# A change to a kernel

A Trainium2 kernel in raw Bass. Each change is traced through the code before it is run; then its result is given, and at the end why.

## The inputs

From the reference program:

~~~python
kernel_name = 'mk_adj_resnorm_d2_adj_r2_be4c98'
~~~

The reference program's inputs, by name, type and shape:

~~~text
x: float32 [64, 128, 512]
adj: float32 [128, 128]
L0_gnn_bias: float32 [128]
L1_gnn_W_lang: float32 [512, 512]
L1_gnn_W_grav: float32 [512, 512]
L1_gnn_W_V: float32 [512, 512]
L1_gnn_W_O: float32 [512, 512]
L1_gnn_gate_logit: float32 []
L1_gnn_log_sigma: float32 []
~~~

## The kernel

This version passes the check below. Parts that the changes do not touch are left out, as marked.

~~~python
import math
from contextlib import ExitStack
import concourse.bass as bass
from concourse import mybir
F32 = mybir.dt.float32
F16 = mybir.dt.float16
BF16 = mybir.dt.bfloat16
I32 = mybir.dt.int32
ALU = mybir.AluOpType
ACT = mybir.ActivationFunctionType
AX = mybir.AxisListType
P = 128
EXPONENT = 0x7F800000
def wait(eng, sem, value):
    if not isinstance(value, int) or value > 0:
        eng.wait_ge(sem, value)
def build(nc, x, adj, bias, wlT, wgT, wv, woT, gate, log_sigma, out):
    B, L, NODES = x.shape
    assert L == P and NODES % P == 0
    KB = NODES // P
    GB = 4
    NG = B // GB
    K_NEAR = max(int(NODES * 0.3), 1)
    ROUNDS = 1
    FIRST_GUESS, COUNTS, TARGET = 0.525, 3, K_NEAR - 4.0
    STEP = 1.0 / (0.3476 * (NODES - 1))
    CB = 4
    NC = B // CB
    LG = P // CB
    CL = L // LG
    SLOTS = 6
    assert NG % 2 == 0 and NG >= 4 and NC % 2 == 0 and NC > SLOTS + 2
    N4 = GB * P
    X_HAT = 2.0 ** 12
    S_SCALE = 1.0 / (X_HAT * X_HAT * B)
    X_UP, W_UP, A_UP, H_UP, K_UP = 2.0 ** 13, 2.0 ** 14, 2.0 ** 12, 1.0, 2.0 ** 14
    XW_DOWN, U_DOWN, VO_DOWN, V_DOWN = 2.0 ** -17, 2.0 ** -8, 2.0 ** -22, 2.0 ** -8
    M_DOWN, HALF_DOWN = 2.0 ** -16, 2.0 ** -6
    ALPHA = 1.0 / (X_UP * W_UP * XW_DOWN * A_UP)
    Z_UNIT = 1.0 / (H_UP * W_UP) / math.sqrt(M_DOWN * U_DOWN)
    BETA = 1.0 / (H_UP * W_UP * W_UP * VO_DOWN * W_UP * V_DOWN * K_UP)
    TAKEN, SELF, PAD, ABOVE = -1e30, -2e30, -3e30, 1e20
    NORM_EPS, LN_EPS, ROW_EPS = 1e-12, 1e-5, 1e-8
    x_chunk = x.rearrange("(c b) (g l) n -> c (b g) l n", b=CB, g=LG)
    x_group = x.rearrange("(g b) l n -> g l b n", b=GB)
    out_group = out.rearrange("(g b) l n -> g l b n", b=GB)
    with ExitStack() as ctx:
        def sb(name, shape, dt=F32):
            return ctx.enter_context(nc.sbuf_tensor(name, shape, dt))
        def sem(name):
            return ctx.enter_context(nc.semaphore(name))
        bank01 = [ctx.enter_context(nc.psum_tensor(f"bank{i}", [P, 512], F32)) for i in range(2)]
        pair23 = ctx.enter_context(nc.psum_tensor("pair23", [P, 2, 512], F32))
        bank = bank01 + [pair23[:, i, :] for i in range(2)]
        bank += [ctx.enter_context(nc.psum_tensor(f"bank{i}", [P, 512], F32)) for i in range(4, 8)]
# ... lines 56 to 59 left out
        ident_up = sb("ident_up", [P, P], F16)
        rn_dram = nc.dram_tensor("rn_dram", [P, GB], F32, kind="Internal").ap()
        item_of = sb("item_of", [P, CB])
        sqn = sb("sqn", [P, KB, CB])
        rinv = sb("rinv", [P, KB, CB])
        rinv_rep = sb("rinv_rep", [P, KB, P])
        self_mark = sb("self_mark", [P, P])
        mask = sb("mask", [P, P])
# ... lines 68 to 74 left out
        chunk_max = sb("chunk_max", [P, NC])
        magn = sb("magn", [P, 8])
# ... lines 77 to 92 left out
        cut = sb("cut", [P, 2, 8 * ROUNDS])
# ... lines 94 to 107 left out
        KIB = 1024
        arena = sb("arena", [P, 198 * KIB // 4])
        def at(start, free, dt=F32):
            size = (2 if dt == F16 else 4)
            n = 1
            for d in free:
                n *= d
            flat = arena[:, start // 4:(start + n * size) // 4]
            if dt == F16:
                flat = flat.bitcast(F16)
            if len(free) == 1:
                return flat
            names = "abcd"[:len(free)]
            spec = f"p ({' '.join(names)}) -> p {' '.join(names)}"
            return flat.rearrange(spec, **dict(zip(names, free)))
        TILES = B * L // P
        xn_h = at(0, [TILES, NODES], F16)
        xn_l = at(64 * KIB, [TILES, NODES], F16)
        xc = [at(k * KIB, [CL, NODES]) for k in (128, 136, 144, 152, 176, 184)]
        sq = [at(k * KIB, [CL // 2, NODES]) for k in (160, 164)]
        S = at(176 * KIB, [KB, NODES])
        work = at(184 * KIB, [KB, NODES + 8])
        ssum = [at((193 + 2 * i) * KIB - KIB // 2, [NODES]) for i in range(2)]
        w3_h = at(136 * KIB, [KB, NODES], F16)
        w3_l = at(140 * KIB, [KB, NODES], F16)
        UPPER = [d * KB - d * (d - 1) // 2 for d in range(KB)]
        BLOCKS = KB * (KB + 1) // 2
# ... lines 135 to 141 left out
        w_raw = [at(k * KIB, [KB, NODES]) for k in (160, 168, 128, 136)]
# ... lines 143 to 148 left out
        A = work[:, :, 0:NODES]
        squares = at(176 * KIB, [KB, NODES])
        squares2 = at(144 * KIB, [KB, NODES])
# ... lines 152 to 172 left out
        HALF = GB // 2
        TURNED = 16 * GB
# ... lines 175 to 202 left out
        x_loaded = [sem(f"x_loaded{i}") for i in range(SLOTS)]
        def three(pe, dst, ah, al, bh, bl, start, stop):
            pe.matmul(dst, ah, bh, start=start, stop=False)
            pe.matmul(dst, ah, bl, start=False, stop=False)
            return pe.matmul(dst, al, bh, start=False, stop=stop)
        def per_item(c):
            return c.unsqueeze(2).broadcast_to([P, GB, P])
        def for_items(m):
            return m.unsqueeze(1).broadcast_to([P, GB, P])
        E_ORDER = list(reversed(range(KB)))
        block = ctx.enter_context(nc.Block())
        @block.sync
        def _(sp):
            for half in range(2):
                mine = slice(half * CL // 2, (half + 1) * CL // 2)
                sp.dma_start(xc[0][:, mine, :], x_chunk[0][:, mine, :]).then_inc(s["first_half"] if half == 0 else x_loaded[0], 16)
            for c in range(1, SLOTS):
                sp.dma_start(xc[c], x_chunk[c]).then_inc(x_loaded[c], 16)
            sp.dma_start(adj_sb[:], adj).then_inc(s["small_in"], 16)
            sp.dma_start(bias_c[:], bias).then_inc(s["small_in"], 16)
            sp.dma_start(gate_c[:], gate.broadcast_to([P, 1])).then_inc(s["small_in"], 16)
            sp.dma_start(ls_c[:], log_sigma.broadcast_to([P, 1])).then_inc(s["small_in"], 16)
            for c in range(SLOTS, NC):
                sp.wait_ge(s["xn_l_ready"], (c - SLOTS + 1) * CL)
                sp.dma_start(xc[c % SLOTS], x_chunk[c]).then_inc(x_loaded[c % SLOTS], 16)
            sp.dma_start(w_raw[1], wgT.rearrange("(k p) e -> p k e", p=P)).then_inc(s["w_in1"], 16)
            sp.wait_ge(s["ssum_ready"], NC)
            sp.dma_start(w_raw[0], wlT.rearrange("(k p) e -> p k e", p=P)).then_inc(s["w_in0"], 16)
            sp.wait_ge(s["xn_l_ready"], (NC - 3) * CL)
            sp.dma_start(w_raw[2], wv.rearrange("(k p) e -> p k e", p=P)).then_inc(s["w_in2"], 16)
            sp.wait_ge(s["xn_l_ready"], (NC - 2) * CL)
            sp.dma_start(w_raw[3], woT.rearrange("(k p) e -> p k e", p=P)).then_inc(s["w_in3"], 16)
            sp.wait_ge(s["w_l_ready"], 1)
            sp.dma_start(first_x, x_group[0]).then_inc(s["w_in2"], 16)
            sp.wait_ge(s["gram_ps"], 4)
            sp.dma_start(xg[0], x_group[0]).then_inc(s["x_in0"], 16)
# ... lines 239 to 266 left out
            def store(g):
                sp.wait_ge(s["o_ready"], g * GB + GB)
                sp.dma_start(out_group[g], y2).then_inc(s["stored"], 16)
# ... lines 270 to 280 left out
            for b in range(GB):
                if b < HALF:
                    sp.wait_ge(s["o_first"], b + 1)
                else:
                    sp.wait_ge(s["o_ready"], (NG - 1) * GB + (b - HALF + 1))
                sp.dma_start(out_group[NG - 1][:, b, :], y2[:, b, :]).then_inc(s["stored"], 16)
            sp.wait_ge(s["stored"], 16 * (NG - 1 + GB))
        @block.gpsimd
        def _(pool):
            cs = s["const_steps"]
            pool.memset(ident[:], 0.0).then_inc(cs, 1)
            pool.memset(item_of[:], 1.0).then_inc(cs, 1)
            pool.memset(ones[:], 1.0).then_inc(cs, 1)
            pool.memset(ident_up[:], 0.0).then_inc(cs, 1)
            pool.memset(self_mark[:], 0.0).then_inc(cs, 1)
            pool.memset(magn[:], 1.0).then_inc(cs, 1)
            pool.memset(ident_neg, 0.0).then_inc(cs, 1)
            pool.memset(eps_c[:], LN_EPS).then_inc(cs, 1)
            pool.wait_ge(cs, 8)
            pool.affine_select(out=ident[:], in_=ident[:], compare_op=ALU.not_equal, fill=1.0, base=0,
                               pattern=[[-1, P]], channel_multiplier=1).then_inc(s["consts_made"], 1)
            pool.affine_select(out=self_mark[:], in_=self_mark[:], compare_op=ALU.not_equal, fill=SELF, base=0,
                               pattern=[[-1, P]], channel_multiplier=1).then_inc(s["consts_made"], 1)
            pool.iota(rank_i[:], [[1, 8 * ROUNDS]], channel_multiplier=0).then_inc(s["rank_made"], 1)
            pool.wait_ge(s["rank_made"], 1)
            pool.tensor_copy(rank[:], rank_i[:]).then_inc(s["rank_made"], 1)
            pool.affine_select(out=item_of[:], in_=item_of[:], compare_op=ALU.is_ge, fill=0.0, base=0,
                               pattern=[[-LG, CB]], channel_multiplier=1).then_inc(cs, 1)
            pool.wait_ge(cs, 9)
            pool.affine_select(out=item_of[:], in_=item_of[:], compare_op=ALU.is_ge, fill=0.0, base=LG - 1,
                               pattern=[[LG, CB]], channel_multiplier=-1).then_inc(s["consts_made"], 1)
            pool.affine_select(out=ident_up[:], in_=ident_up[:], compare_op=ALU.not_equal, fill=1.0 / HALF_DOWN,
                               base=0, pattern=[[-1, P]], channel_multiplier=1).then_inc(s["picks_made"], 1)
            pool.affine_select(out=ident_neg, in_=ident_neg, compare_op=ALU.not_equal, fill=-1.0, base=0,
                               pattern=[[-1, P]], channel_multiplier=1).then_inc(s["picks_made"], 1)
            for c in range(NC):
                if c == 2:
                    pool.wait_ge(s["small_in"], 64)
                    pool.affine_select(out=mask[:], in_=adj_sb[:], compare_op=ALU.not_equal, fill=0.0, base=0,
                                       pattern=[[-1, P]], channel_multiplier=1).then_inc(s["consts_made"], 1)
                for t in range(CL):
                    pool.wait_ge(s["xn_h_ready"], c * CL + t + 1)
                    pool.tensor_tensor(xn_l[:, c * CL + t, :], xc[c % SLOTS][:, t, :], xn_h[:, c * CL + t, :],
                                       ALU.subtract).then_inc(s["xn_l_ready"], 1)
            def low(dst, raw, hi, pieces, done):
                n = dst.shape[1]
                for i in range(pieces):
                    mine = slice(i * n // pieces, (i + 1) * n // pieces)
                    last = pool.tensor_tensor(dst[:, mine, :], raw[:, mine, :], hi[:, mine, :], ALU.subtract)
                last.then_inc(done, 1)
            def blocks(m):
                return m.rearrange("p k (c n) -> p (k c) n", n=P)
# ... lines 333 to 346 left out
            def low_h(g, slot, b):
                pool.wait_ge(s["hh_ready"], g * GB - GB + (b + 1))
                pool.tensor_tensor(h_l[:, b, :], h[slot][:, b, :], h_h[:, b, :], ALU.subtract).then_inc(s["hl_ready"], 1)
# ... lines 350 to 372 left out
        def _(pe):
            pe.wait_ge(s["consts_made"], 1)
            def keep_warm(n):
                for i in range(n):
                    pe.matmul(bank[4][:, 0:P], ones[:], ident[:], start=True, stop=True)
            keep_warm(16)
            pe.wait_ge(s["consts_made"], 3)
            pe.wait_ge(s["picks_made"], 2)
            def item_sums(c, slot):
                pe.wait_ge(s["ssum_ready"], c + 1)
                wait(pe, s["nrm_in"], c)
                for k in range(KB):
                    mm = pe.matmul(bank[7][:, k * CB:(k + 1) * CB], ssum[slot][:, k * P:(k + 1) * P], item_of[:],
                                   start=True, stop=True)
                mm.then_inc(s["nrm_ps"], 1)
            def spread(c, slot):
                pe.wait_ge(s["rinv_ready"], c + 1)
                wait(pe, s["xn_ready"], c * CL - CL)
                for k in range(KB):
                    mm = pe.transpose(bank[5 + slot][:, k * P:(k + 1) * P],
                                      rinv_rep[:, k, :], ident[:])
                mm.then_inc(s["spread_ps"], 1)
            def cross_product(r, xh, xl, start, stop):
                mine = slice(r * P, (r + 1) * P)
                pe.matmul(cross_ps[r], xh[:, mine], xl[:, mine], start=start, stop=stop, skip_group_check=True)
            def gram(c, rows, first=False, last=False, ts=range(CL)):
                for t in ts:
                    for r in rows:
                        o = bass.ds(c * CL + t, 1) if not isinstance(c, int) else slice(c * CL + t, c * CL + t + 1)
                        xh = xn_h[:, o, :].rearrange("p a n -> p (a n)")
                        xl = xn_l[:, o, :].rearrange("p a n -> p (a n)")
                        begin = first and t == 0
                        end = last and t == CL - 1
                        mine, right = slice(r * P, (r + 1) * P), slice((r + 1) * P, NODES)
                        if not begin or r == 0:
                            cross_product(r, xh, xl, start=(begin and r == 0), stop=(end and r == 0))
                        mm = pe.matmul(bank[r][:, 0:NODES - r * P], xh[:, mine], xh[:, r * P:], start=begin,
                                       stop=(end and r == KB - 1))
                        if begin and r:
                            cross_product(r, xh, xl, start=False, stop=False)
                        if r < KB - 1:
                            pe.matmul(bank[r][:, P:NODES - r * P], xh[:, mine], xl[:, right], start=False, stop=False)
                            mm = pe.matmul(bank[r][:, P:NODES - r * P], xl[:, mine], xh[:, right], start=False,
                                           stop=end)
                        if end:
                            mm.then_inc(s["gram_ps"], 1)
            def finish_diagonal(r):
                pe.wait_ge(s["cross_out"], r + 1)
                pe.matmul(bank[r][:, 0:P], ident[:], cross[:, r, :], start=False, stop=False, skip_group_check=True)
                pe.matmul(bank[r][:, 0:P], cross[:, r, :], ident[:], start=False, stop=True,
                          skip_group_check=True).then_inc(s["gram_full"], 1)
            def turn(dst, i, j):
                return pe.transpose(dst, S[:, i, j * P:(j + 1) * P], ident[:])
            def rows_01(c, slot, t, first=False, last=False):
                pe.wait_ge(s["xn_l_ready"], c * CL + (t + 1))
                gram(c, (0, 1), first=first, last=last, ts=range(t, t + 1))
            item_sums(0, 0)
            keep_warm(9)
            spread(0, 0)
            item_sums(1, 1)
            keep_warm(4)
            rows_01(0, 0, 0, first=True)
            rows_01(0, 0, 1)
            spread(1, 1)
            item_sums(2, 0)
            rows_01(0, 0, 2)
            rows_01(0, 0, 3)
            rows_01(1, 1, 0)
            spread(2, 0)
            rows_01(1, 1, 1)
            item_sums(3, 1)
            rows_01(1, 1, 2)
            rows_01(1, 1, 3)
            with pe.Fori(0, (NC - 4) // 2) as j:
                for u in (2, 3):
                    c = j * 2 + u
                    spread(c + 1, (u + 1) % 2)
                    rows_01(c, u % 2, 0)
                    rows_01(c, u % 2, 1)
                    item_sums(c + 2, u % 2)
                    rows_01(c, u % 2, 2)
                    rows_01(c, u % 2, 3)
            for c in range(NC - 2, NC):
                if c + 1 < NC:
                    spread(c + 1, (c + 1) % 2)
                for t in range(CL):
                    rows_01(c, c % 2, t, last=(c == NC - 1))
            gram(0, range(2, KB), first=True, ts=range(0, 2))
            finish_diagonal(0)
            finish_diagonal(1)
# ... lines 463 to 476 left out
            for c in range(2, NC):
# ... lines 478 to 480 left out
                    gram(c, range(2, 3), last=True)
                    gram(c, range(3, KB), last=True)
                if c == 3:
                    pe.wait_ge(s["magn_ready"], 4)
                    pe.wait_ge(s["magn_x"], 2)
                    pe.transpose(bank[4][0:8, 0:P], magn[:], ident[:]).then_inc(s["magn_all_ready"], 1)
                if c == 5:
                    pe.wait_ge(s["roots_made"], 2)
# ... lines 489 to 522 left out
            OUT_OF_ROW = [2, 4, 6, 7]
# ... lines 524 to 751 left out
        def _(act):
            act.preload_act_table_set("sqrt_and_others")
            def square(c, half):
                if c == 0 and half == 0:
                    act.wait_ge(s["first_half"], 16)
                else:
                    act.wait_ge(x_loaded[c % SLOTS], 16 * (c // SLOTS + 1))
                if c == 0 and half == 1:
                    act.activation(pair23[:, 0, :], xc[0][:, 2, :], ACT.Square).then_inc(s["first_half"], 1)
                    act.activation(pair23[:, 1, :], xc[0][:, 3, :], ACT.Square).then_inc(s["sq_ready"], 1)
                elif half == 0:
                    wait(act, s["ssum_ready"], c - 1)
                    act.activation(sq[c % 2], xc[c % SLOTS][:, 0:CL // 2, :], ACT.Square).then_inc(s["sq_ready"], 1)
                else:
                    wait(act, s["ssum_ready"], c)
                    act.activation(pair23[:], xc[c % SLOTS][:, CL // 2:, :], ACT.Square).then_inc(s["sq_ready"], 1)
            def root(c):
                act.wait_ge(s["nrm_in"], c + 1)
                act.activation(sqn[:], sqn[:], ACT.Sqrt).then_inc(s["nrm_ready"], 1)
            def repeat(c):
                act.wait_ge(s["rinv_made"], c + 1)
                wait(act, s["spread_ps"], c)
                act.activation(rinv_rep[:].rearrange("p k (b g) -> p (k b) g", b=CB),
                               rinv[:].rearrange("p k b -> p (k b)").unsqueeze(2).broadcast_to([P, KB * CB, LG]),
                               ACT.Copy).then_inc(s["rinv_ready"], 1)
            def high(c, ts):
                n = 1 if c < 2 else len(ts)
                for t in range(ts[0], ts[-1] + 1, n):
                    act.wait_ge(s["xn_ready"], c * CL + t + n)
                    act.activation(xn_h[:, c * CL + t:c * CL + t + n, :], xc[c % SLOTS][:, t:t + n, :],
                                   ACT.Copy).then_inc(s["xn_h_ready"], n)
# ... lines 783 to 789 left out
            high(0, range(0, CL // 2))
            square(2, 1)
            root(1)
            for c in range(1, NC):
                repeat(c)
                high(c - 1, range(CL // 2, CL))
                if c + 2 < NC:
                    square(c + 2, 0)
                    square(c + 2, 1)
                high(c, range(0, CL // 2))
                if c + 1 < NC:
                    root(c + 1)
            high(NC - 1, range(CL // 2, CL))
            def s_out(dst, src):
                act.activation(dst, src, ACT.Copy, scale=S_SCALE).then_inc(s["S_ready"], 1)
            def cross_out(r):
                act.wait_ge(s["gram_ps"], r + 1)
                act.wait_ge(s["spread_ps"], NC)
                act.activation(cross[:, r, :], cross_ps[r], ACT.Copy).then_inc(s["cross_out"], 1)
            act.wait_ge(s["consts_made"], 4)
            act.wait_ge(s["xn_l_ready"], (NC - SLOTS + 1) * CL)
            for n, i in enumerate((1, 0)):
                act.wait_ge(s[f"w_in{i}"], 16)
                wait(act, s["magn_ready"], n)
                act.activation(squares, w_raw[i], ACT.Square, accum_out=magn[:, i:i + 1]).then_inc(s["magn_ready"], 1)
            cross_out(0)
            cross_out(1)
            act.wait_ge(s["magn_ready"], 2)
            act.wait_ge(s["xn_l_ready"], NC * CL)
            act.wait_ge(s["gram_full"], 2)
            s_out(S[:, 0, :], bank[0][:])
            s_out(S[:, 1, P:], bank[1][:, 0:NODES - P])
            def deviation(pair):
                act.wait_ge(s["var_ready"], pair + 1)
                act.activation(guess[:, 3, :], guess[:, 3, :], ACT.Sqrt).then_inc(s["deviation_ready"], 1)
            def fill_out(dst, src, scale=1.0):
                act.activation(dst, src, ACT.Copy, scale=scale).then_inc(s["work_23_ready"], 1)
# ... lines 827 to 829 left out
                act.activation(dst, src, ACT.Copy).then_inc(s["S_ready"], 1)
            fill_out(work[:, 2, 0:2 * P], bank[5][:, 0:2 * P])
            fill_out(work[:, 3, 0:2 * P], bank[6][:, 0:2 * P])
            act.wait_ge(s["w_in2"], 16)
            act.wait_ge(s["magn_x"], 2)
            act.activation(squares2, w_raw[2], ACT.Square, accum_out=magn[:, 2:3]).then_inc(s["magn_ready"], 1)
            deviation(0)
            act.wait_ge(s["magn_ready"], 3)
            act.activation(squares2[:, 0, 0:P], adj_sb[:], ACT.Square,
                           accum_out=magn[:, 4:5]).then_inc(s["magn_ready"], 1)
            act.wait_ge(s["scale_steps"], 2)
            act.activation(magn_top[:], magn_top[:], ACT.Sqrt).then_inc(s["roots_made"], 1)
            act.wait_ge(s["roots_made"], 1)
            act.activation(magn_diag[:], ident[0:8, 0:8], ACT.Copy, scale=magn_top[:]).then_inc(s["roots_made"], 1)
# ... lines 844 to 888 left out
            def turned_high(i, j):
                act.wait_ge(s["wn_ps"], (1 - i) * KB + j + 1)
                act.activation(wn_h[i][:, j, :], bank[4 + j % 2][:], ACT.Copy).then_inc(s["wn_h_ready"], 1)
            def turned_low(i, j):
                act.wait_ge(s["wn_rest"], (1 - i) * KB + j + 1)
                act.activation(wn_l[i][:, j, :], bank[4 + j % 2][:], ACT.Copy).then_inc(s["wn_out"], 1)
# ... lines 895 to 903 left out
            def upper_high(i):
                act.wait_ge(s["u_out"], (2 - i) * (2 * KB - 1))
                act.activation(u_h[i], u_raw[i], ACT.Copy).then_inc(s["w_h_ready"], 1)
# ... lines 907 to 942 left out
            def x_biased(items):
                act.activation(xg[0][:, items, :], xg[0][:, items, :], ACT.Identity,
                               bias=bias_c[:]).then_inc(s["x_biased"], 1)
# ... lines 946 to 958 left out
            def an_high(i):
                act.wait_ge(s["an_f"], i + 1)
                act.activation(an_h[:, i, :], A[:, i, :], ACT.Copy).then_inc(s["an_h_ready"], 1)
# ... lines 962 to 987 left out
            def half_high(g, i, src, ready, done):
                act.wait_ge(ready, g + 1)
                act.activation(half_h[i], src, ACT.Copy, scale=HALF_DOWN).then_inc(done, 1)
            def v_high(g, b):
                act.wait_ge(s["v_ps"], g * GB + (b + 1))
                act.activation(v_h[:, b, :], bank[b][:], ACT.Copy, scale=V_DOWN).then_inc(s["v_h_ready"], 1)
# ... lines 994 to 1136 left out
        def _(dve):
            def sum_squares(c):
                low = sq[c % 2]
                if c == 0:
                    dve.wait_ge(s["sq_ready"], 1)
                    dve.tensor_tensor(low[:, 0, :], low[:, 0, :], low[:, 1, :], ALU.add).then_inc(s["half_summed"], 1)
                    dve.wait_ge(s["first_half"], 17)
                    dve.wait_ge(s["half_summed"], 1)
                    dve.tensor_tensor(low[:, 0, :], pair23[:, 0, :], low[:, 0, :],
                                      ALU.add).then_inc(s["half_summed"], 1)
                    dve.wait_ge(s["sq_ready"], 2)
                    dve.wait_ge(s["half_summed"], 2)
                    dve.tensor_tensor(ssum[0], pair23[:, 1, :], low[:, 0, :], ALU.add).then_inc(s["ssum_ready"], 1)
                    return
                dve.wait_ge(s["sq_ready"], 2 * c + 2)
                dve.tensor_tensor(low[:, 0, :], pair23[:, 0, :], low[:, 0, :], ALU.add).then_inc(s["half_summed"], 1)
                dve.tensor_tensor(pair23[:, 1, :], pair23[:, 1, :], low[:, 1, :], ALU.add).then_inc(s["half_summed"], 1)
                dve.wait_ge(s["half_summed"], 2 * c + 2)
                wait(dve, s["nrm_ps"], c - 1)
                dve.tensor_tensor(ssum[c % 2], pair23[:, 1, :], low[:, 0, :], ALU.add).then_inc(s["ssum_ready"], 1)
            def squared_norms(c):
                dve.wait_ge(s["nrm_ps"], c + 1)
                wait(dve, s["rinv_made"], c)
                dve.tensor_scalar(sqn[:].rearrange("p k b -> p (k b)"), bank[7][:, 0:KB * CB], NORM_EPS * NORM_EPS,
                                  0.0, ALU.max, ALU.max, accum_out=chunk_max[:, c:c + 1]).then_inc(s["nrm_in"], 1)
            def inverse_norms(c):
                dve.wait_ge(s["nrm_ready"], c + 1)
                wait(dve, s["rinv_ready"], c)
                dve.reciprocal(rinv[:], sqn[:]).then_inc(s["rinv_made"], 1)
            def normalise(c):
                dve.wait_ge(s["spread_ps"], c + 1)
                n = 1 if c < 2 else CL // 2
                for t in range(0, CL, n):
                    dve.scalar_tensor_tensor(xc[c % SLOTS][:, t:t + n, :], xc[c % SLOTS][:, t:t + n, :], X_HAT,
                                             bank[5 + c % 2][:].unsqueeze(1).broadcast_to([P, n, NODES]),
                                             ALU.mult, ALU.mult).then_inc(s["xn_ready"], n)
            sum_squares(0)
            squared_norms(0)
            inverse_norms(0)
            sum_squares(1)
            normalise(0)
            squared_norms(1)
            for c in range(1, NC):
                inverse_norms(c)
                if c + 1 < NC:
                    sum_squares(c + 1)
                normalise(c)
                if c + 1 < NC:
                    squared_norms(c + 1)
            dve.wait_ge(s["nrm_in"], NC)
            dve.tensor_reduce(magn[:, 5:6], chunk_max[:], AX.X, ALU.max).then_inc(s["magn_x"], 1)
            dve.wait_ge(s["xn_l_ready"], NC * CL)
            dve.memset(work[:, :, NODES:], PAD).then_inc(s["work_ready"], 1)
            dve.wait_ge(s["consts_made"], 4)
            dve.wait_ge(s["w_in3"], 16)
            dve.scalar_tensor_tensor(squares2, w_raw[3], 1.0, w_raw[3], ALU.mult, ALU.mult,
                                     accum_out=magn[:, 3:4]).then_inc(s["magn_x"], 1)
            def fill_work(r, done):
                dve.wait_ge(s["S_ready"], done)
                dve.tensor_copy(work[:, r, 0:NODES], S[:, r, :]).then_inc(s["work_ready"], 1)
                dve.wait_ge(s["work_ready"], 1 + 2 * r + 1)
                dve.tensor_tensor(work[:, r, r * P:(r + 1) * P], work[:, r, r * P:(r + 1) * P], self_mark[:],
                                  ALU.add).then_inc(s["work_ready"], 1)
            def x_low(g, slot, items):
# ... lines 1201 to 1204 left out
                if items[-1] == GB - 1:
                    low.then_inc(s["x_l_ready"], 1)
            def xw_low(g, first, items=range(GB)):
                for b in items:
                    dve.wait_ge(s["xw_h_ready"], g * GB + (b + 1))
# ... lines 1210 to 1212 left out
            MEAN, D, VAR, DEV, HIGH, NEED, LEFT, COUNT, PACE, T = range(10)
            C, U = T + COUNTS, T + 2 * COUNTS
# ... lines 1215 to 1454 left out
            def first_stats(g, b):
                dve.wait_ge(s["y_ready"], g * GB + (b + 1))
                dve.bn_stats(stats[:, b, :], y[:, b, :]).then_inc(s["stat1_steps"], 1)
# ... lines 1458 to 1484 left out
            def second_stats(g, b):
                dve.wait_ge(s["y2_ready"], g * GB + (b + 1))
                dve.bn_stats(stats2[:, b, :], y2[:, b, :]).then_inc(s["stat2_steps"], 1)
            def second_moments(g):
                moments(g, stats2, mv2, s["ln2_var"], s["stat2_steps"], ln2)
            def second_factors(g):
                newton(g, ln2, s["ln2_exp"], s["ln2_steps"], ln2[:, 3, :], 3).then_inc(s["ln2_steps"], 1)
                dve.wait_ge(s["ln2_steps"], g * 3 + 3)
            def second_norm(b):
                dve.tensor_scalar(y2[:, b, :], y2[:, b, :], mv2[:, b, 0:1], ln2[:, 3, b:b + 1], ALU.subtract,
                                  ALU.mult).then_inc(s["o_ready"], 1)
# ... lines 1496 to 1504 left out
            def half_low(g, i, src, done):
                dve.scalar_tensor_tensor(half_l[i], src, HALF_DOWN, half_h[i], ALU.mult,
                                         ALU.subtract).then_inc(done, 1)
# ... lines 1508 to 1805 left out
def kernel(**inputs):
# ... lines 1807 to 1822 left out
    args = [nc.dram_tensor(f"in_{n}", a.shape, mybir.dt.from_np(a.dtype), kind="ExternalInput").ap()
            for n, a in arrays.items()]
    res = nc.dram_tensor("out_dram", arrays["x"].shape, F32, kind="ExternalOutput").ap()
# ... lines 1826 to 1829 left out
~~~

## The check

Each version is built for the chip and then run in the instruction-level simulator with its race detector on. The run must end, and the outputs must be finite and agree with the reference within bounds. A version can fail by a data race, a semaphore race, a deadlock, NaN or inf, wrong values, a read of memory that it has not written, or a refusal by the build. The simulator fills memory that was never written with NaN and refuses most reads of bytes that still belong to an earlier tile.

## Change 1, to the kernel above

~~~diff
--- before.py
+++ after.py
@@ -28,8 +28,12 @@
     NC = B // CB
     LG = P // CB
     CL = L // LG
-    SLOTS = 6
-    assert NG % 2 == 0 and NG >= 4 and NC % 2 == 0 and NC > SLOTS + 2
+    SLOTS = 7
+    SB = 2 * CB
+    SG = P // SB
+    NS = NC // 2 - 1
+    NU = 2 + NS
+    assert NG % 2 == 0 and NG >= 4 and NC % 2 == 0 and NC == 16 and SG * SB == P
     N4 = GB * P
     X_HAT = 2.0 ** 12
     S_SCALE = 1.0 / (X_HAT * X_HAT * B)
@@ -42,6 +46,17 @@
     TAKEN, SELF, PAD, ABOVE = -1e30, -2e30, -3e30, 1e20
     NORM_EPS, LN_EPS, ROW_EPS = 1e-12, 1e-5, 1e-8
     x_chunk = x.rearrange("(c b) (g l) n -> c (b g) l n", b=CB, g=LG)
+    x_pair = x.rearrange("(s b) (g l) n -> s (b g) l n", b=SB, g=SG)
+    def x_rows(c):
+        if c < 2:
+            return x_chunk[c]
+        return x_pair[c // 2][:, (c % 2) * CL:(c % 2 + 1) * CL, :]
+    def unit_of(c):
+        return c if c < 2 else c // 2 + 1
+    def chunks_to(u):
+        return u + 1 if u < 2 else 2 * u
+    def items_of(u):
+        return CB if u < 2 else SB
     x_group = x.rearrange("(g b) l n -> g l b n", b=GB)
     out_group = out.rearrange("(g b) l n -> g l b n", b=GB)
     with ExitStack() as ctx:
@@ -60,8 +75,9 @@
         ident_up = sb("ident_up", [P, P], F16)
         rn_dram = nc.dram_tensor("rn_dram", [P, GB], F32, kind="Internal").ap()
         item_of = sb("item_of", [P, CB])
-        sqn = sb("sqn", [P, KB, CB])
-        rinv = sb("rinv", [P, KB, CB])
+        item_of_pair = sb("item_of_pair", [P, SB])
+        sqn = sb("sqn", [P, KB * SB])
+        rinv = sb("rinv", [P, KB * SB])
         rinv_rep = sb("rinv_rep", [P, KB, P])
         self_mark = sb("self_mark", [P, P])
         mask = sb("mask", [P, P])
@@ -123,7 +139,7 @@
         TILES = B * L // P
         xn_h = at(0, [TILES, NODES], F16)
         xn_l = at(64 * KIB, [TILES, NODES], F16)
-        xc = [at(k * KIB, [CL, NODES]) for k in (128, 136, 144, 152, 176, 184)]
+        xc = [at(k * KIB, [CL, NODES]) for k in (144, 152, 128, 136, 176, 184, 168)]
         sq = [at(k * KIB, [CL // 2, NODES]) for k in (160, 164)]
         S = at(176 * KIB, [KB, NODES])
         work = at(184 * KIB, [KB, NODES + 8])
@@ -217,21 +233,22 @@
                 mine = slice(half * CL // 2, (half + 1) * CL // 2)
                 sp.dma_start(xc[0][:, mine, :], x_chunk[0][:, mine, :]).then_inc(s["first_half"] if half == 0 else x_loaded[0], 16)
             for c in range(1, SLOTS):
-                sp.dma_start(xc[c], x_chunk[c]).then_inc(x_loaded[c], 16)
+                sp.dma_start(xc[c], x_rows(c)).then_inc(x_loaded[c], 16)
             sp.dma_start(adj_sb[:], adj).then_inc(s["small_in"], 16)
             sp.dma_start(bias_c[:], bias).then_inc(s["small_in"], 16)
             sp.dma_start(gate_c[:], gate.broadcast_to([P, 1])).then_inc(s["small_in"], 16)
             sp.dma_start(ls_c[:], log_sigma.broadcast_to([P, 1])).then_inc(s["small_in"], 16)
             for c in range(SLOTS, NC):
                 sp.wait_ge(s["xn_l_ready"], (c - SLOTS + 1) * CL)
-                sp.dma_start(xc[c % SLOTS], x_chunk[c]).then_inc(x_loaded[c % SLOTS], 16)
-            sp.dma_start(w_raw[1], wgT.rearrange("(k p) e -> p k e", p=P)).then_inc(s["w_in1"], 16)
+                sp.dma_start(xc[c % SLOTS], x_rows(c)).then_inc(x_loaded[c % SLOTS], 16)
+            sp.wait_ge(s["xn_l_ready"], (NC - 6) * CL)
+            sp.dma_start(w_raw[2], wv.rearrange("(k p) e -> p k e", p=P)).then_inc(s["w_in2"], 16)
+            sp.wait_ge(s["xn_l_ready"], (NC - 5) * CL)
+            sp.dma_start(w_raw[3], woT.rearrange("(k p) e -> p k e", p=P)).then_inc(s["w_in3"], 16)
             sp.wait_ge(s["ssum_ready"], NC)
             sp.dma_start(w_raw[0], wlT.rearrange("(k p) e -> p k e", p=P)).then_inc(s["w_in0"], 16)
-            sp.wait_ge(s["xn_l_ready"], (NC - 3) * CL)
-            sp.dma_start(w_raw[2], wv.rearrange("(k p) e -> p k e", p=P)).then_inc(s["w_in2"], 16)
             sp.wait_ge(s["xn_l_ready"], (NC - 2) * CL)
-            sp.dma_start(w_raw[3], woT.rearrange("(k p) e -> p k e", p=P)).then_inc(s["w_in3"], 16)
+            sp.dma_start(w_raw[1], wgT.rearrange("(k p) e -> p k e", p=P)).then_inc(s["w_in1"], 16)
             sp.wait_ge(s["w_l_ready"], 1)
             sp.dma_start(first_x, x_group[0]).then_inc(s["w_in2"], 16)
             sp.wait_ge(s["gram_ps"], 4)
@@ -290,13 +307,14 @@
             cs = s["const_steps"]
             pool.memset(ident[:], 0.0).then_inc(cs, 1)
             pool.memset(item_of[:], 1.0).then_inc(cs, 1)
+            pool.memset(item_of_pair[:], 1.0).then_inc(cs, 1)
             pool.memset(ones[:], 1.0).then_inc(cs, 1)
             pool.memset(ident_up[:], 0.0).then_inc(cs, 1)
             pool.memset(self_mark[:], 0.0).then_inc(cs, 1)
             pool.memset(magn[:], 1.0).then_inc(cs, 1)
             pool.memset(ident_neg, 0.0).then_inc(cs, 1)
             pool.memset(eps_c[:], LN_EPS).then_inc(cs, 1)
-            pool.wait_ge(cs, 8)
+            pool.wait_ge(cs, 9)
             pool.affine_select(out=ident[:], in_=ident[:], compare_op=ALU.not_equal, fill=1.0, base=0,
                                pattern=[[-1, P]], channel_multiplier=1).then_inc(s["consts_made"], 1)
             pool.affine_select(out=self_mark[:], in_=self_mark[:], compare_op=ALU.not_equal, fill=SELF, base=0,
@@ -306,13 +324,18 @@
             pool.tensor_copy(rank[:], rank_i[:]).then_inc(s["rank_made"], 1)
             pool.affine_select(out=item_of[:], in_=item_of[:], compare_op=ALU.is_ge, fill=0.0, base=0,
                                pattern=[[-LG, CB]], channel_multiplier=1).then_inc(cs, 1)
-            pool.wait_ge(cs, 9)
+            pool.wait_ge(cs, 10)
             pool.affine_select(out=item_of[:], in_=item_of[:], compare_op=ALU.is_ge, fill=0.0, base=LG - 1,
                                pattern=[[LG, CB]], channel_multiplier=-1).then_inc(s["consts_made"], 1)
             pool.affine_select(out=ident_up[:], in_=ident_up[:], compare_op=ALU.not_equal, fill=1.0 / HALF_DOWN,
                                base=0, pattern=[[-1, P]], channel_multiplier=1).then_inc(s["picks_made"], 1)
             pool.affine_select(out=ident_neg, in_=ident_neg, compare_op=ALU.not_equal, fill=-1.0, base=0,
                                pattern=[[-1, P]], channel_multiplier=1).then_inc(s["picks_made"], 1)
+            pool.affine_select(out=item_of_pair[:], in_=item_of_pair[:], compare_op=ALU.is_ge, fill=0.0, base=0,
+                               pattern=[[-SG, SB]], channel_multiplier=1).then_inc(cs, 1)
+            pool.wait_ge(cs, 11)
+            pool.affine_select(out=item_of_pair[:], in_=item_of_pair[:], compare_op=ALU.is_ge, fill=0.0, base=SG - 1,
+                               pattern=[[SG, SB]], channel_multiplier=-1).then_inc(s["picks_made"], 1)
             for c in range(NC):
                 if c == 2:
                     pool.wait_ge(s["small_in"], 64)
@@ -378,18 +401,22 @@
             keep_warm(16)
             pe.wait_ge(s["consts_made"], 3)
             pe.wait_ge(s["picks_made"], 2)
-            def item_sums(c, slot):
-                pe.wait_ge(s["ssum_ready"], c + 1)
-                wait(pe, s["nrm_in"], c)
+            def item_sums(u):
+                n = items_of(u)
+                if u == 2:
+                    pe.wait_ge(s["picks_made"], 3)
+                pe.wait_ge(s["ssum_ready"], chunks_to(u))
+                wait(pe, s["nrm_in"], u)
                 for k in range(KB):
-                    mm = pe.matmul(bank[7][:, k * CB:(k + 1) * CB], ssum[slot][:, k * P:(k + 1) * P], item_of[:],
-                                   start=True, stop=True)
+                    mm = pe.matmul(bank[7][:, k * n:(k + 1) * n], ssum[min(u, 1)][:, k * P:(k + 1) * P],
+                                   item_of[:] if u < 2 else item_of_pair[:], start=True, stop=True)
                 mm.then_inc(s["nrm_ps"], 1)
-            def spread(c, slot):
-                pe.wait_ge(s["rinv_ready"], c + 1)
-                wait(pe, s["xn_ready"], c * CL - CL)
+            def spread(u):
+                pe.wait_ge(s["rinv_ready"], u + 1)
+                if u > 1:
+                    pe.wait_ge(s["xn_ready"], chunks_to(u - 2) * CL)
                 for k in range(KB):
-                    mm = pe.transpose(bank[5 + slot][:, k * P:(k + 1) * P],
+                    mm = pe.transpose(bank[5 + u % 2][:, k * P:(k + 1) * P],
                                       rinv_rep[:, k, :], ident[:])
                 mm.then_inc(s["spread_ps"], 1)
             def cross_product(r, xh, xl, start, stop):
@@ -423,40 +450,40 @@
                           skip_group_check=True).then_inc(s["gram_full"], 1)
             def turn(dst, i, j):
                 return pe.transpose(dst, S[:, i, j * P:(j + 1) * P], ident[:])
-            def rows_01(c, slot, t, first=False, last=False):
+            def rows_01(c, t, first=False, last=False):
                 pe.wait_ge(s["xn_l_ready"], c * CL + (t + 1))
                 gram(c, (0, 1), first=first, last=last, ts=range(t, t + 1))
-            item_sums(0, 0)
+            item_sums(0)
             keep_warm(9)
-            spread(0, 0)
-            item_sums(1, 1)
+            spread(0)
+            item_sums(1)
             keep_warm(4)
-            rows_01(0, 0, 0, first=True)
-            rows_01(0, 0, 1)
-            spread(1, 1)
-            item_sums(2, 0)
-            rows_01(0, 0, 2)
-            rows_01(0, 0, 3)
-            rows_01(1, 1, 0)
-            spread(2, 0)
-            rows_01(1, 1, 1)
-            item_sums(3, 1)
-            rows_01(1, 1, 2)
-            rows_01(1, 1, 3)
-            with pe.Fori(0, (NC - 4) // 2) as j:
-                for u in (2, 3):
-                    c = j * 2 + u
-                    spread(c + 1, (u + 1) % 2)
-                    rows_01(c, u % 2, 0)
-                    rows_01(c, u % 2, 1)
-                    item_sums(c + 2, u % 2)
-                    rows_01(c, u % 2, 2)
-                    rows_01(c, u % 2, 3)
-            for c in range(NC - 2, NC):
-                if c + 1 < NC:
-                    spread(c + 1, (c + 1) % 2)
+            rows_01(0, 0, first=True)
+            rows_01(0, 1)
+            spread(1)
+            rows_01(0, 2)
+            rows_01(0, 3)
+            item_sums(2)
+            rows_01(1, 0)
+            rows_01(1, 1)
+            spread(2)
+            rows_01(1, 2)
+            rows_01(1, 3)
+            for i in range(NS):
+                a, u = 2 * i + 2, i + 2
+                rows_01(a, 0)
+                if i == 0:
+                    rows_01(a, 1)
+                if u + 1 < NU:
+                    item_sums(u + 1)
+                if i:
+                    rows_01(a, 1)
+                rows_01(a, 2)
+                rows_01(a, 3)
+                if u + 1 < NU:
+                    spread(u + 1)
                 for t in range(CL):
-                    rows_01(c, c % 2, t, last=(c == NC - 1))
+                    rows_01(a + 1, t, last=(i == NS - 1))
             gram(0, range(2, KB), first=True, ts=range(0, 2))
             finish_diagonal(0)
             finish_diagonal(1)
@@ -481,8 +508,8 @@
                     gram(c, range(2, 3), last=True)
                     gram(c, range(3, KB), last=True)
                 if c == 3:
-                    pe.wait_ge(s["magn_ready"], 4)
-                    pe.wait_ge(s["magn_x"], 2)
+                    pe.wait_ge(s["magn_ready"], 5)
+                    pe.wait_ge(s["magn_x"], 1)
                     pe.transpose(bank[4][0:8, 0:P], magn[:], ident[:]).then_inc(s["magn_all_ready"], 1)
                 if c == 5:
                     pe.wait_ge(s["roots_made"], 2)
@@ -765,14 +792,16 @@
                 else:
                     wait(act, s["ssum_ready"], c)
                     act.activation(pair23[:], xc[c % SLOTS][:, CL // 2:, :], ACT.Square).then_inc(s["sq_ready"], 1)
-            def root(c):
-                act.wait_ge(s["nrm_in"], c + 1)
-                act.activation(sqn[:], sqn[:], ACT.Sqrt).then_inc(s["nrm_ready"], 1)
-            def repeat(c):
-                act.wait_ge(s["rinv_made"], c + 1)
-                wait(act, s["spread_ps"], c)
-                act.activation(rinv_rep[:].rearrange("p k (b g) -> p (k b) g", b=CB),
-                               rinv[:].rearrange("p k b -> p (k b)").unsqueeze(2).broadcast_to([P, KB * CB, LG]),
+            def root(u):
+                n = KB * items_of(u)
+                act.wait_ge(s["nrm_in"], u + 1)
+                act.activation(sqn[:, 0:n], sqn[:, 0:n], ACT.Sqrt).then_inc(s["nrm_ready"], 1)
+            def repeat(u):
+                n, times = KB * items_of(u), P // items_of(u)
+                act.wait_ge(s["rinv_made"], u + 1)
+                wait(act, s["spread_ps"], u)
+                act.activation(rinv_rep[:].rearrange("p k (b g) -> p (k b) g", g=times),
+                               rinv[:, 0:n].unsqueeze(2).broadcast_to([P, n, times]),
                                ACT.Copy).then_inc(s["rinv_ready"], 1)
             def high(c, ts):
                 n = 1 if c < 2 else len(ts)
@@ -790,31 +819,70 @@
             high(0, range(0, CL // 2))
             square(2, 1)
             root(1)
-            for c in range(1, NC):
-                repeat(c)
-                high(c - 1, range(CL // 2, CL))
-                if c + 2 < NC:
-                    square(c + 2, 0)
-                    square(c + 2, 1)
-                high(c, range(0, CL // 2))
-                if c + 1 < NC:
-                    root(c + 1)
-            high(NC - 1, range(CL // 2, CL))
+            repeat(1)
+            high(0, range(CL // 2, CL))
+            square(3, 0)
+            high(1, range(0, CL // 2))
+            square(3, 1)
+            high(1, range(CL // 2, CL))
+            square(4, 0)
+            root(2)
+            square(4, 1)
+            repeat(2)
+            def weight_square(n, i):
+                act.wait_ge(s[f"w_in{i}"], 16)
+                if n == 0:
+                    act.wait_ge(s["consts_made"], 4)
+                    act.wait_ge(s["xn_l_ready"], (NC - 4) * CL)
+                wait(act, s["magn_ready"], n)
+                act.activation(squares, w_raw[i], ACT.Square, accum_out=magn[:, i:i + 1]).then_inc(s["magn_ready"], 1)
+            FRONT, BACK = range(0, CL // 2), range(CL // 2, CL)
+            for i in range(NS):
+                a, u = 2 * i + 2, i + 2
+                high(a, FRONT)
+                if i == 0:
+                    square(5, 0)
+                    high(a, BACK)
+                    square(5, 1)
+                    high(a + 1, FRONT)
+                    square(6, 0)
+                    root(u + 1)
+                    high(a + 1, BACK)
+                    repeat(u + 1)
+                    square(6, 1)
+                    square(7, 0)
+                    square(7, 1)
+                else:
+                    if i + 2 < NS:
+                        square(a + 4, 0)
+                    high(a, BACK)
+                    if i + 2 < NS:
+                        square(a + 4, 1)
+                    if i == NS - 1:
+                        weight_square(0, 2)
+                    if u + 1 < NU:
+                        root(u + 1)
+                    high(a + 1, FRONT)
+                    if u + 1 < NU:
+                        repeat(u + 1)
+                    if i + 2 < NS:
+                        square(a + 5, 0)
+                    if i == NS - 1:
+                        weight_square(1, 3)
+                    high(a + 1, BACK)
+                    if i + 2 < NS:
+                        square(a + 5, 1)
             def s_out(dst, src):
                 act.activation(dst, src, ACT.Copy, scale=S_SCALE).then_inc(s["S_ready"], 1)
             def cross_out(r):
                 act.wait_ge(s["gram_ps"], r + 1)
-                act.wait_ge(s["spread_ps"], NC)
+                act.wait_ge(s["spread_ps"], NU)
                 act.activation(cross[:, r, :], cross_ps[r], ACT.Copy).then_inc(s["cross_out"], 1)
-            act.wait_ge(s["consts_made"], 4)
-            act.wait_ge(s["xn_l_ready"], (NC - SLOTS + 1) * CL)
-            for n, i in enumerate((1, 0)):
-                act.wait_ge(s[f"w_in{i}"], 16)
-                wait(act, s["magn_ready"], n)
-                act.activation(squares, w_raw[i], ACT.Square, accum_out=magn[:, i:i + 1]).then_inc(s["magn_ready"], 1)
+            weight_square(2, 0)
+            weight_square(3, 1)
             cross_out(0)
             cross_out(1)
-            act.wait_ge(s["magn_ready"], 2)
+            act.wait_ge(s["magn_ready"], 4)
             act.wait_ge(s["xn_l_ready"], NC * CL)
             act.wait_ge(s["gram_full"], 2)
             s_out(S[:, 0, :], bank[0][:])
@@ -830,11 +898,7 @@
                 act.activation(dst, src, ACT.Copy).then_inc(s["S_ready"], 1)
             fill_out(work[:, 2, 0:2 * P], bank[5][:, 0:2 * P])
             fill_out(work[:, 3, 0:2 * P], bank[6][:, 0:2 * P])
-            act.wait_ge(s["w_in2"], 16)
-            act.wait_ge(s["magn_x"], 2)
-            act.activation(squares2, w_raw[2], ACT.Square, accum_out=magn[:, 2:3]).then_inc(s["magn_ready"], 1)
             deviation(0)
-            act.wait_ge(s["magn_ready"], 3)
             act.activation(squares2[:, 0, 0:P], adj_sb[:], ACT.Square,
                            accum_out=magn[:, 4:5]).then_inc(s["magn_ready"], 1)
             act.wait_ge(s["scale_steps"], 2)
@@ -1148,27 +1212,48 @@
                     dve.wait_ge(s["half_summed"], 2)
                     dve.tensor_tensor(ssum[0], pair23[:, 1, :], low[:, 0, :], ALU.add).then_inc(s["ssum_ready"], 1)
                     return
+                sums_begun(c)
+                sums_done(c)
+            def steps_to(c):
+                return 2 * c + max(0, (c - 2) // 2)
+            def sums_begun(c):
+                low = sq[c % 2]
                 dve.wait_ge(s["sq_ready"], 2 * c + 2)
                 dve.tensor_tensor(low[:, 0, :], pair23[:, 0, :], low[:, 0, :], ALU.add).then_inc(s["half_summed"], 1)
+            def sums_done(c):
+                low = sq[c % 2]
                 dve.tensor_tensor(pair23[:, 1, :], pair23[:, 1, :], low[:, 1, :], ALU.add).then_inc(s["half_summed"], 1)
-                dve.wait_ge(s["half_summed"], 2 * c + 2)
-                wait(dve, s["nrm_ps"], c - 1)
-                dve.tensor_tensor(ssum[c % 2], pair23[:, 1, :], low[:, 0, :], ALU.add).then_inc(s["ssum_ready"], 1)
-            def squared_norms(c):
-                dve.wait_ge(s["nrm_ps"], c + 1)
-                wait(dve, s["rinv_made"], c)
-                dve.tensor_scalar(sqn[:].rearrange("p k b -> p (k b)"), bank[7][:, 0:KB * CB], NORM_EPS * NORM_EPS,
-                                  0.0, ALU.max, ALU.max, accum_out=chunk_max[:, c:c + 1]).then_inc(s["nrm_in"], 1)
-            def inverse_norms(c):
-                dve.wait_ge(s["nrm_ready"], c + 1)
-                wait(dve, s["rinv_ready"], c)
-                dve.reciprocal(rinv[:], sqn[:]).then_inc(s["rinv_made"], 1)
-            def normalise(c):
-                dve.wait_ge(s["spread_ps"], c + 1)
+                n = steps_to(c) + 2
+                dve.wait_ge(s["half_summed"], n)
+                if c < 2 or c % 2 == 0:
+                    if c == 2:
+                        dve.wait_ge(s["nrm_ps"], 1)
+                    dve.tensor_tensor(ssum[c % 2], pair23[:, 1, :], low[:, 0, :], ALU.add).then_inc(s["ssum_ready"], 1)
+                else:
+                    dve.tensor_tensor(low[:, 0, :], pair23[:, 1, :], low[:, 0, :],
+                                      ALU.add).then_inc(s["half_summed"], 1)
+                    dve.wait_ge(s["half_summed"], n + 1)
+                    dve.wait_ge(s["ssum_ready"], c)
+                    dve.wait_ge(s["nrm_ps"], unit_of(c))
+                    dve.tensor_tensor(ssum[1], low[:, 0, :], ssum[0], ALU.add).then_inc(s["ssum_ready"], 1)
+            def squared_norms(u):
+                n = KB * items_of(u)
+                dve.wait_ge(s["nrm_ps"], u + 1)
+                wait(dve, s["rinv_made"], u)
+                dve.tensor_scalar(sqn[:, 0:n], bank[7][:, 0:n], NORM_EPS * NORM_EPS,
+                                  0.0, ALU.max, ALU.max, accum_out=chunk_max[:, u:u + 1]).then_inc(s["nrm_in"], 1)
+            def inverse_norms(u):
+                n = KB * items_of(u)
+                dve.wait_ge(s["nrm_ready"], u + 1)
+                wait(dve, s["rinv_ready"], u)
+                dve.reciprocal(rinv[:, 0:n], sqn[:, 0:n]).then_inc(s["rinv_made"], 1)
+            def normalise(c, halves=(0, 1)):
+                u = unit_of(c)
+                dve.wait_ge(s["spread_ps"], u + 1)
                 n = 1 if c < 2 else CL // 2
-                for t in range(0, CL, n):
+                for t in range(halves[0] * CL // 2, (halves[-1] + 1) * CL // 2, n):
                     dve.scalar_tensor_tensor(xc[c % SLOTS][:, t:t + n, :], xc[c % SLOTS][:, t:t + n, :], X_HAT,
-                                             bank[5 + c % 2][:].unsqueeze(1).broadcast_to([P, n, NODES]),
+                                             bank[5 + u % 2][:].unsqueeze(1).broadcast_to([P, n, NODES]),
                                              ALU.mult, ALU.mult).then_inc(s["xn_ready"], n)
             sum_squares(0)
             squared_norms(0)
@@ -1176,21 +1261,41 @@
             sum_squares(1)
             normalise(0)
             squared_norms(1)
-            for c in range(1, NC):
-                inverse_norms(c)
-                if c + 1 < NC:
-                    sum_squares(c + 1)
-                normalise(c)
-                if c + 1 < NC:
-                    squared_norms(c + 1)
-            dve.wait_ge(s["nrm_in"], NC)
-            dve.tensor_reduce(magn[:, 5:6], chunk_max[:], AX.X, ALU.max).then_inc(s["magn_x"], 1)
+            inverse_norms(1)
+            sum_squares(2)
+            normalise(1)
+            sum_squares(3)
+            squared_norms(2)
+            inverse_norms(2)
+            sum_squares(4)
+            normalise(2)
+            for i in range(NS):
+                a, u = 2 * i + 2, i + 2
+                if i == 0:
+                    normalise(a + 1, (0,))
+                    sum_squares(5)
+                    normalise(a + 1, (1,))
+                    squared_norms(u + 1)
+                    inverse_norms(u + 1)
+                    sum_squares(6)
+                else:
+                    if u + 1 < NU:
+                        sum_squares(a + 3)
+                    normalise(a + 1, (0,))
+                    normalise(a + 1, (1,))
+                    if u + 1 < NU:
+                        squared_norms(u + 1)
+                        if i + 2 < NS:
+                            sums_begun(a + 4)
+                        inverse_norms(u + 1)
+                        if i + 2 < NS:
+                            sums_done(a + 4)
+                if u + 1 < NU:
+                    normalise(a + 2)
+            dve.wait_ge(s["nrm_in"], NU)
+            dve.tensor_reduce(magn[:, 5:6], chunk_max[:, 0:NU], AX.X, ALU.max).then_inc(s["magn_x"], 1)
             dve.wait_ge(s["xn_l_ready"], NC * CL)
             dve.memset(work[:, :, NODES:], PAD).then_inc(s["work_ready"], 1)
-            dve.wait_ge(s["consts_made"], 4)
-            dve.wait_ge(s["w_in3"], 16)
-            dve.scalar_tensor_tensor(squares2, w_raw[3], 1.0, w_raw[3], ALU.mult, ALU.mult,
-                                     accum_out=magn[:, 3:4]).then_inc(s["magn_x"], 1)
             def fill_work(r, done):
                 dve.wait_ge(s["S_ready"], done)
                 dve.tensor_copy(work[:, r, 0:NODES], S[:, r, :]).then_inc(s["work_ready"], 1)
~~~

### Trace

1. Hunks in order.
 - Constants: SLOTS 6→7, plus SB=8, SG=16, NS=7, NU=9. With 128 partitions, CB=4 and NC=16, LG=32, CL=4, B=64. KB is NODES/128; the 8 KiB spacing of `xc` gives NODES=512 and KB=4.
 - Views and helpers: `x_pair`, `x_rows`, `unit_of`, `chunks_to`, `items_of`.
 - SBUF: `item_of_pair` is new; `sqn` and `rinv` go to 32 columns.
 - `xc`: seven slots at 144, 152, 128, 136, 176, 184, 168 KiB.
 - SP: chunk loads and the order of the weight loads.
 - Pool: ninth memset, `const_steps` thresholds 9, 10, 11, third `picks_made`.
 - PE: `item_sums`, `spread` by unit (banks 7, 5, 6); the Fori is unrolled; `magn_ready` 5, `magn_x` 1.
 - ACT: `root`, `repeat`, new order, `weight_square` for all four weights.
 - DVE: sums by pair, `half_summed` counts, units in the norms, w_raw[3] square removed.

2. Pair layout. `x_pair` puts partition p = b*16+g, with 8 rows of l per partition; chunk 2s takes l 0..3 and 2s+1 takes 4..7. Merging (b g) is regular: g steps 8 rows and b steps 128 = 16*8. Chunks 0 and 1 keep the old layout and hold items 0..7; pair s=1 starts at item 8. All 64 items are covered once. The gram sums over rows, so row placement does not alter it.

3. Constants on Pool. The memsets are ident, item_of, item_of_pair, ones, ident_up, self_mark, magn, ident_neg and eps_c: nine, so `wait_ge(cs, 9)` is exact. The `item_of` select makes 10, and the first pair select 11. The pair selects keep p-16b >= 0 and 15+16b-p >= 0, hence p//16 == b. The reader is PE's `item_sums(2)`, behind `picks_made` 3, which only the last select reaches.

4. Are slots overwritten too early? Chunk 7 goes to slot 0 after `xn_l_ready` 4, when chunk 0 is finished; chunk 15 goes to slot 1 after 36, when chunk 8 is finished. Last users of slots 0..6 are chunks 14, 15, 9, 10, 11, 12, 13.
 - w_raw[2] at 128 (slot 2, chunk 9) waits 40.
 - w_raw[3] at 136 (slot 3, chunk 10) waits 44.
 - w_raw[0] at 160 covers `sq` and waits `ssum_ready` 16.
 - w_raw[1] at 168 (slot 6, chunk 13) waits 56.
 - `squares` at 176 (slot 4, chunk 11) waits 48.
 - S and work are written after 64.
 Slot 6 occupies 168..176, beside `sq` at 160..168. Each `xn_l_ready` threshold equals the finished chunk count times 4.

5. `half_summed`. Chunks 0, 1, 2 give two increments each, chunk 3 three, chunk 4 two, chunk 5 three. Totals before c=0..6 are 0, 2, 4, 6, 9, 11, 14. `steps_to` gives 0, 2, 4, 6, 8+1, 10+1, 12+2. The counts agree. For odd c, `n + 1` covers the in-place `low` result, and `ssum_ready` c covers ssum[0].

6. Can ssum be overwritten while PE reads it? Chunk 2 writes ssum[0] after `nrm_ps` 1 (unit 0). Chunk 3 writes ssum[1] after `nrm_ps` 2, chunk 5 after 3, chunk 15 after 8. Units from 2 on read only ssum[1]. Chunk 4 overwrites ssum[0], last read by chunk 3's final add; `sq_ready` 10 requires square(4,1), which waited `ssum_ready` 4, so that add had completed.

7. sq and pair23. square(c,0) waits `ssum_ready` c-1, so chunk c-2 has left sq[c%2]; square(c,1) waits c, so chunk c-1 has left banks 2 and 3. Each chunk still increments `ssum_ready` once. ACT's squares stay in chunk order: 2..7 by the prologue and i=0, then 8, 9 at i=1, up to 14, 15 at i=4. No bank 2/3 overlap remains between ACT and DVE.

8. Norm chain. `item_sums(u)` writes bank 7 after `nrm_in` u, so DVE has read the prior unit. Unit 2 fills four blocks of 8 columns, 32 in all, matching `bank[7][:, 0:n]` and `sqn`. `squared_norms(u)` waits `rinv_made` u; `inverse_norms(u)` waits `rinv_ready` u; `repeat(u)` waits `spread_ps` u. For u=2, `times` is 16 and 32*16 = 512 elements fill `rinv_rep`. `spread(u)` reuses its bank after chunks_to(u-2)*4: 4, 8, 16 for u=2, 3, 4. `unit_of(3)` is 2 and `unit_of(15)` is 8, which match the banks read by `normalise`.

9. Cycle test, start. The seven unseen ACT lines lie before high(0,FRONT) and are not part of the diff. root(1) needs sn1, after norm0. sq3B needs sum2, and DVE issues sum2 before norm1; high1F needs norm1, whose spread1 needs repeat1 and rows (0,0), (0,1). sum3 needs sq3B, which follows high1F. sn2 needs item_sums(2) after rows (0,3), given by high0B. root2, sq4B, repeat2 then feed inv2, sum4, spread2, norm2. Nothing waits backwards.

10. Trips. i=0: high2F needs norm2; sq5B needs sum4; high3F needs only norm3's first half; sum5 precedes the second half. root3 needs item_sums(3) after rows (2,1). sum6 needs sq6B, after repeat3, after inv3, which DVE has already issued. i=1: sq8B needs sum7; begun8 needs `sq_ready` 18 from sq8B, which ACT issues before root4; inv4 follows root4; repeat4 follows high5F, met by norm5; sq9B needs done8. Trips 2 to 4 repeat this. i=5 has sum15 and unit 8. i=6: weight_square(0,2) needs loads released at 40 and `xn_l_ready` 48, both before chunk 14; weight_square(1,3) needs 44. No cycle.

11. Removed DVE square of w_raw[3], with its waits `consts_made` 4 and `w_in3`. ACT now waits both, and PE's transpose waits `magn_ready` 5 (four weights, one adj) and `magn_x` 1. Columns 0..5 are written, 6 and 7 hold the memset 1.0. Pool's `small_in` wait and mask precede its last `xn_l_ready` increments, which DVE still awaits. Other readers of w_raw[3] lie in left-out lines; nothing printed shows one free of this chain.

12. The adj square lost `magn_ready` 3 and `magn_x` 2, which protected `squares2` from two full writes; both writers are gone. Its 144 KiB place was slot 0, chunk 14, cleared by ACT's `xn_l_ready` 64. S overlays `squares` behind `magn_ready` 4.

13. `chunk_max` is reduced over 0:NU, all nine written. Banks 2 and 3 enter the gram after item_sums(8) saw `ssum_ready` 16. SBUF grows by 160 bytes per partition; the total cannot be formed. The Trainium skill's PSUM page lists a PSUM bank collision between engines as an error; banks 5 to 7 keep handshakes both ways.

14. Weighing. No fault was found. The riskiest new access is the split pair sum into ssum[1], closed by `dve.wait_ge(s["nrm_ps"], unit_of(c))` together with the `steps_to` counts. The remaining risk is a left-out wait on a changed count such as `magn_x` or `magn_ready`. The version is expected to pass.

Verdict before the run: it passes the check (chance of passing: 85 in 100).

### Result

The version passed the check. It also gave the right result on a Trainium2 chip.

## Why change 1 passed

A near version deadlocked:

~~~text
DeadlockException: Deadlock detected!
simulate(): machine quiescent with 35 timeline(s) still parked — deadlock:
  core 0 I-1028: parked on SemWait { wait: SyncWait { sync_type: semaphore, id: 116, ant_name: Some("xn_l_ready"), wait_mode: sem_ge_imm, wait_value: Some(17), wait_reg: None }, receive_overhead_ns: 29 }
  core 0 I-4604: parked on SemWait { wait: SyncWait { sync_type: semaphore, id: 107, ant_name: Some("ssum_ready"), wait_mode: sem_ge_imm, wait_value: Some(7), wait_reg: None }, receive_overhead_ns: 8 }
[cut]
~~~

From that version to this one:

~~~diff
--- before.py
+++ after.py
@@ -1227,5 +1227,6 @@
                 dve.wait_ge(s["half_summed"], n)
                 if c < 2 or c % 2 == 0:
-                    wait(dve, s["nrm_ps"], c - 1)
+                    if c == 2:
+                        dve.wait_ge(s["nrm_ps"], 1)
                     dve.tensor_tensor(ssum[c % 2], pair23[:, 1, :], low[:, 0, :], ALU.add).then_inc(s["ssum_ready"], 1)
                 else:
~~~

The easiest place to break is the write of `ssum[c % 2]` for an even chunk. After the change `nrm_ps` counts units, not chunks. In the earlier passing kernel, one increment per chunk made `c - 1` mean that chunk `c - 2` had been summed. The near version kept that expression, so chunk 6 waits for `nrm_ps` 5. That needs `item_sums(4)`, which first waits `ssum_ready` 8, while chunk 6's own add makes 7. DVE also issues `normalise(4)` after `sum_squares(6)`.

The message fits. `xn_l_ready` 17 is likely PE in `rows_01(4, 0)`, ahead of `item_sums(4)`. `ssum_ready` 7 is likely ACT in `square(7, 1)`. The DVE wait itself is not among the printed entries.

This version waits only at chunk 2, for `nrm_ps` 1: unit 0 was the last PE reader of `ssum[0]`. Later units read `ssum[1]`, guarded by `dve.wait_ge(s["nrm_ps"], unit_of(c))`. From chunk 4 on, `ssum[0]` is read only by DVE's pair add, and `square(c, 1)` waits `ssum_ready` c before releasing `sq_ready` `2 * c + 2`. The rule comes from the code: a wait must count what its semaphore now counts, and its increment must not depend on the waiter.

The trace in hindsight. The forecast was right. Step 6 decided the buffer reuse: units from 2 on read only `ssum[1]`, and `sq_ready` 10 implies `ssum_ready` 4 before chunk 4 overwrites `ssum[0]`. Steps 9 and 10 rightly found no cycle, though step 10 did not spell out that `square(7, 1)` waits for `ssum_ready` 7, where the near version likely stopped. Steps 9 and 11 leaned on left-out lines, the ACT start and other readers of `w_raw[3]`; the pass settles those doubts in the simulator, as it does the unseen waits on `magn_x` and `magn_ready` in step 14. The chip run gave the right result.

To carry over. When a change makes a semaphore count pairs where it counted single chunks, recompute every wait on it in the new unit, and check that the awaited increment does not need the waiting instruction's own result.
